# A change to a kernel

A Trainium2 kernel in Tile for eight cores. Each change is traced through the code before it is run; then its result is given, and at the end why.

## The inputs

From the reference program:

~~~python
kernel_name = 'mk_adj_resnorm_d4_adj_r2_817e0f'
~~~

The reference program's inputs, by name, type and shape, before any split over the cores:

~~~text
x: bfloat16 [2048, 256]
adj: bfloat16 [2048, 2048]
L0_gnn_W: bfloat16 [4, 64, 64]
L0_gnn_V: bfloat16 [4, 2, 64, 1]
L0_gnn_enc_bn_gamma: bfloat16 [256]
L0_gnn_enc_bn_beta: bfloat16 [256]
L0_gnn_enc_mlp_W: bfloat16 [256, 256]
L0_gnn_enc_mlp_b: bfloat16 [256]
L0_gnn_enc_mlp_bn_gamma: bfloat16 [256]
L0_gnn_enc_mlp_bn_beta: bfloat16 [256]
L0_gnn_dec_mlp_W: bfloat16 [256, 256]
L0_gnn_dec_mlp_b: bfloat16 [256]
L0_gnn_dec_mlp_bn_gamma: bfloat16 [256]
L0_gnn_dec_mlp_bn_beta: bfloat16 [256]
L1_gnn_W: bfloat16 [256, 256]
L2_gnn_Wq: bfloat16 [256, 256]
L2_gnn_bq: bfloat16 [256]
L2_gnn_Wk: bfloat16 [256, 256]
L2_gnn_bk: bfloat16 [256]
L2_gnn_Wv: bfloat16 [256, 256]
L2_gnn_bv: bfloat16 [256]
L3_gnn_W: bfloat16 [256, 256]
L3_gnn_b: bfloat16 [256]
~~~

## The kernel

This version passes the check below. Parts that the changes do not touch are left out, as marked.

~~~python
import concourse.bass as bass
from concourse import mybir
from concourse.kernels.custom_comms.operand import get_peer_info
from concourse.libnrt import ArmIdentity
from concourse.masks import make_identity
CORES = ("core_a", "core_b", "hbm")
AF = mybir.ActivationFunctionType
OP = mybir.AluOpType
AX = mybir.AxisListType
BF = mybir.dt.bfloat16
F32 = mybir.dt.float32
I32 = mybir.dt.int32
ET = mybir.EngineType
EPS_BN = 1e-6
EPS_LN = 1e-5
EPS_DEG = 1e-8
def input_shard_spec():
    return {"x": (CORES, None), "adj": (CORES, None)}
def kernel(tc, ins, outs):
    nc = tc.nc
    groups = [list(range(8))]
    out = outs[0]
    with tc.sbuf_pool(name="sb", bufs=1) as sb:
        def tile(shape, dt, name, tag=None, bufs=1):
            return sb.tile(shape, dt, name=name, tag=tag or name, bufs=bufs)
        recv = {}
        half = ([128, 8, 256], BF)
        for name, (shape, dt) in dict(
            f2=([128, 8, 256], BF), xw=([128, 8, 2, 4, 66], BF), st1=([128, 8, 12], F32),
            st2=([128, 8, 12], F32), h0=half, h1=half, st3=([128, 8, 12], F32), x10=half, x11=half,
            x2t0=half, x2t1=half, v=([128, 8, 2, 256], BF), x30=half, x31=half, o0=half, o1=half,
        ).items():
            recv[name] = tile(shape, dt, "g_" + name)
        names = list(recv)
        with tc.collective(replica_groups=groups, shared_outs=[t[120:128] if n == "f2" else t[:] for n, t in recv.items()], sems=len(names)) as cc:
            def gather(name, src, pattern="R p f -> S p R f", dst=None):
                sem = cc.sems[names.index(name)]
                dst = recv[name][:] if dst is None else dst
                inc = cc.remote_dma_broadcast_einops(dst, src, remote_sem=sem, repeat=pattern)
                cc.wait_inc(sem, inc, acquire=[dst])
                return recv[name]
            def collect(srcs, dst):
                by_place = {(a.logical, a.pa.rid): a.pa for a in (ArmIdentity(k, n=128) for k in range(128))}
                for arm in tc.SwitchCoreId([ET.Pool, ET.SP], n=128):
                    rank = arm.logical % 8
                    chip = [by_place[arm.logical - rank + r, arm.pa.rid] for r in range(8)]
                    routes = [get_peer_info(pa, chip[0]) for pa in chip]
                    if rank:
                        for name, src in srcs:
                            cc.remote_dma(recv[name][:, rank, :], src, remote_sem=cc.sems[names.index(name)], pid=routes[rank].peer_pid,
                                          routing_id=routes[rank].peer_routing_id, dma_engine_mask=routes[rank].peer_dma_mask)
                    else:
                        for c, (name, src) in enumerate(srcs):
                            nc.sync.dma_start(out=dst[:, c, 0], in_=src)
                        for c, (name, src) in enumerate(srcs):
                            got = recv[name][:, 1:8, :]
                            cc.wait_inc(cc.sems[names.index(name)], sum(bin(p.peer_dma_mask).count("1") for p in routes[1:]), acquire=[got])
                            nc.sync.dma_start(out=dst[:, c, 1:8], in_=got)
            with tc.manual_schedule(engines={ET.PE, ET.DVE, ET.Activation}):
                body(tc, nc, sb, tile, ins, out, gather, recv, collect)
def body(tc, nc, sb, tile, ins, out, gather, recv, collect):
    V, S, PE, G = nc.vector, nc.scalar, nc.tensor, nc.gpsimd
    def ts(out, in0, s1, op0, s2=None, op1=None):
        if op1 is None:
            V.tensor_scalar(out=out, in0=in0, scalar1=s1, scalar2=None, op0=op0)
        else:
            V.tensor_scalar(out=out, in0=in0, scalar1=s1, scalar2=s2, op0=op0, op1=op1)
    def tt(out, a, b, op, eng=None):
        (eng or V).tensor_tensor(out=out, in0=a, in1=b, op=op)
    def stt(out, a, s, b, op0, op1):
        V.scalar_tensor_tensor(out=out, in0=a, scalar=s, in1=b, op0=op0, op1=op1)
    wl = tile([128, 2, 64], BF, "wl")
    nc.scalar.dma_start(out=wl[:], in_=ins["L0_gnn_W"][:, :, :].rearrange("(c h) d e -> (h d) c e", h=2))
    vb = tile([128, 2, 2, 64], BF, "vb")
    for hh, eng in enumerate((nc.sync, nc.scalar)):
        eng.dma_start(out=vb[hh * 64:(hh + 1) * 64].rearrange("p c k e -> p c (k e)"),
                      in_=ins["L0_gnn_V"][:, :, :, :].rearrange("(c t) k d o -> t c (k d o)", t=2)[hh:hh + 1].to_broadcast([64, 2, 128]))
    x = tile([128, 2, 256], BF, "x")
    nc.sync.dma_start(out=x[:], in_=ins["x"][:, :].rearrange("(c p) f -> p c f", p=128))
    adj = tile([128, 2, 2048], BF, "adj")
    for q in range(2):
        nc.sync.dma_start(out=adj[:, :, q * 1024:(q + 1) * 1024], in_=ins["adj"][:, q * 1024:(q + 1) * 1024].rearrange("(c p) j -> p c j", p=128))
    wnames = ["L0_gnn_enc_mlp_W", "L0_gnn_dec_mlp_W", "L1_gnn_W", "L2_gnn_Wq", "L2_gnn_Wk", "L2_gnn_Wv", "L3_gnn_W"]
    vec_names = ["L0_gnn_enc_bn_gamma", "L0_gnn_enc_bn_beta", "L0_gnn_enc_mlp_b", "L0_gnn_enc_mlp_bn_gamma",
                 "L0_gnn_enc_mlp_bn_beta", "L0_gnn_dec_mlp_b", "L0_gnn_dec_mlp_bn_gamma", "L0_gnn_dec_mlp_bn_beta",
                 "L2_gnn_bq"]
    nv = len(vec_names)
    wall = tile([128, len(wnames), 2, 256], BF, "wall")
    wload = {n: wall[:, k] for k, n in enumerate(wnames)}
    vecs = tile([16, 256], BF, "vecs")
    rows = tile([1, 2, 256], BF, "rows")
# ... lines 92 to 96 left out
    S.activation(warm[:], ones[:, 0:2], AF.Sigmoid)
    ident = tile([128, 128], BF, "ident")
    make_identity(nc, ident[:])
    f2g = recv["f2"]
    G.memset(f2g[0:96], 0.0)
    G.memset(f2g[96:120], 0.0)
    bd = tile([128, 2, 128], BF, "bd")
    V.memset(bd[:], 0.0)
    xwo = tile([128, 2, 4, 66], BF, "xwo")
    V.memset(xwo[:, :, :, 64:66], 1.0)
    identf = tile([128, 8], F32, "identf")
    V.tensor_copy(identf[:], ident[:, 120:128])
    onecol = tile([128, 1], F32, "onecol")
    V.tensor_reduce(out=onecol[:], in_=identf[:, 4:8], axis=AX.X, op=OP.add)
    ident2 = tile([128, 128], BF, "ident2")
    ts(ident2[:], ident[:], 2.0, OP.mult)
    with tc.psum_pool(name="psA", bufs=1) as ps:
        def ptile(shape, dt, tag, bufs):
            return ps.tile(shape, dt, name=tag, tag=tag, bufs=bufs)
        def small(shape, dt):
            return ptile(shape, dt, "small", 2)
        def preheat(n):
            hz = small([128, 512], F32)
            for k in range(n):
                PE.matmul(hz[:], lhsT=ones[:], rhs=ones[:].unsqueeze(1).to_broadcast([128, 4, 128]), start=True, stop=True)
        preheat(6)
        px = small([128, 2, 2, 128], BF)
        for fc in range(2):
            for c in range(2):
                PE.transpose(px[:, fc, c, :], x[:, c, fc * 128:(fc + 1) * 128], ident[:])
        xt = tile([128, 2, 256], BF, "xt")
        S.copy(xt[:], px[:].rearrange("p a b c -> p a (b c)"))
        preheat(2)
        wvm = tile([128, 2, 2, 64], F32, "wvm")
        wvr = tile([128, 2, 2], F32, "wvr")
        tt(wvm[:], vb[:], wl[:].unsqueeze(2).to_broadcast([128, 2, 2, 64]), OP.mult)
        V.tensor_reduce(out=wvr[:], in_=wvm[:], axis=AX.X, op=OP.add)
        wvf = wv[:].rearrange("p a k b -> p (a k b)")
# ... lines 135 to 138 left out
        for hh in range(2):
            rws = slice(hh * 64, (hh + 1) * 64)
            o = (1 + hh) * 128 + 124 + hh
            V.tensor_copy(wvf[rws, o:o + 387:386], wvr[rws, :, 0])
        p = small([128, 256], F32)
        for c in range(2):
            PE.matmul(p[:], lhsT=wv[:, c, 0, :], rhs=xt[:, c, :], start=(c == 0), stop=(c == 1))
        f2 = tile([128, 256], BF, "f2")
        ts(f2[:], p[:], onecol[:, 0:1], OP.add)
        gather("f2", f2[120:128], dst=f2g[120:128])
        f1 = tile([128, 4, 256], BF, "f1", "f1")
        for c in range(2):
            p = small([128, 2, 256], F32)
            for hh in range(2):
                PE.matmul(p[:, hh, :], lhsT=wv[:, c, 1 + hh, :], rhs=xt[:, c, :], start=True, stop=True)
            if c == 0:
                tt(f1[:, 0:2, :], p[:], identf[:, 0:2].unsqueeze(2).to_broadcast([128, 2, 256]), OP.add)
            else:
                for hh in range(2):
                    S.activation(f1[:, 2 + hh, :], p[:, hh, :], AF.Identity, bias=identf[:, 2 + hh:3 + hh])
        for hh in range(2):
            rws = slice(hh * 64, (hh + 1) * 64)
            V.tensor_copy(bd[rws, :, hh * 64:(hh + 1) * 64], wl[rws, :, :])
        p = small([128, 2, 2, 128], F32)
        for c in range(2):
            for fc in range(2):
                PE.matmul(p[:, c, fc, :], lhsT=xt[:, fc, c * 128:(c + 1) * 128], rhs=bd[:, fc, :], start=True, stop=True)
        S.copy(xwo[:, :, :, 0:64], p[:].rearrange("p c f (h d) -> p c (f h) d", d=64))
        xwg = gather("xw", xwo[:], pattern="R p c h d -> S p R c h d")
        V.memset(wall[:, :, 0, 0:1], 0.0)
        for n in wnames[:2]:
            nc.sync.dma_start(out=wload[n], in_=ins[n][:, :].rearrange("(c p) f -> p c f", p=128))
        for k, n in enumerate(vec_names):
            nc.sync.dma_start(out=vecs[k:k + 1, :], in_=ins[n][:].unsqueeze(0))
        for n in wnames[2:]:
            nc.sync.dma_start(out=wload[n], in_=ins[n][:, :].rearrange("(c p) f -> p c f", p=128))
        for k, n in enumerate(("L2_gnn_bv", "L3_gnn_b")):
            nc.sync.dma_start(out=rows[:, k, :], in_=ins[n][:].unsqueeze(0))
        adjt = tile([128, 16, 256], BF, "adjt")
        def adj_transpose(q, c, copy):
            p = small([128, 4, 128], BF)
            for k in range(4):
                jc = 4 * q + k
                PE.transpose(p[:, k, :], adj[:, c, jc * 128:(jc + 1) * 128], ident[:])
            copy(adjt[:, 4 * q:4 * q + 4, c * 128:(c + 1) * 128], p[:])
        et = [tile([128, 16, 256], BF, "et%d" % h) for h in range(4)]
        nm01 = tile([128, 16, 256], BF, "nm01")
# ... lines 186 to 189 left out
        def z_group(g):
            h, q = divmod(g, 4)
            z = ptile([128, 4, 256], F32, "z", 2)
            for k in range(4):
                jc = 4 * q + k
                PE.matmul(z[:, k, :], lhsT=f2g[:, jc // 2, (jc % 2) * 128:(jc % 2 + 1) * 128], rhs=f1[:, h, :], start=True, stop=True)
            S.activation(et[h][:, 4 * q:4 * q + 4, :], z[:], AF.Sigmoid)
        def prod(h, q, eng=None):
            sl = slice(4 * q, 4 * q + 4)
            tt(et[h][:, sl, :], et[h][:, sl, :], adjt[:, sl, :], OP.mult, eng)
        def tree(h, n, eng=None):
            if n == 8:
                mx = mxs[h] = tile([128, 8, 256], BF, "mx%d" % h, "mx", 2)
                tt(mx[:], et[h][:, 0:8, :], et[h][:, 8:16, :], OP.max, eng)
            else:
                mx = mxs[h]
                tt(mx[:, 0:n, :], mx[:, 0:n, :], mx[:, n:2 * n, :], OP.max, eng)
        pmx = {}
        def max_transpose(h):
            p = pmx[h] = small([128, 2, 128], BF)
            for c in range(2):
                PE.transpose(p[:, c, :], mxs[h][:, 0, c * 128:(c + 1) * 128], ident[:])
        def max_diag(h):
            nm = tile([128, 2], F32, "nm%d" % h)
            V.tensor_reduce(out=nm[:], in_=pmx[h][:], axis=AX.X, op=OP.max, negate=True)
            for c in range(2):
                ts(dg[h][:, c, :], ident[:], nm[:, c:c + 1], OP.mult, 0.0, OP.min)
            ts(nmax[:, h, :], nm[:], 0.0, OP.min)
        mbs = {}
        def max_bcast_mm(h):
            mbs[h] = small([128, 256], F32)
            PE.matmul(mbs[h][:], lhsT=ones[:], rhs=dg[h][:].rearrange("p c i -> p (c i)"), start=True, stop=True)
        def max_bcast_copy(h):
            mb = tile([128, 256], BF, "mb%d" % h)
            V.tensor_copy(mb[:], mbs[h][:])
            mbs[h] = mb
        def sub(h, q):
            sl = slice(4 * q, 4 * q + 4)
            tt(et[h][:, sl, :], et[h][:, sl, :], mbs[h][:].unsqueeze(1).to_broadcast([128, 4, 256]), OP.add)
        def exp_sb(h, q):
            S.activation(et[h][:, 8 * q:8 * q + 8, :], et[h][:, 8 * q:8 * q + 8, :], AF.Exp)
        def exp_ps(h, q):
            db = dg[h][:].rearrange("p c i -> p (c i)").unsqueeze(1).to_broadcast([128, 2, 256])
            z = ptile([128, 4, 256], F32, "z", 2)
            for k in range(2):
                jc = 4 * q + 2 * k
                PE.matmul(z[:, 2 * k:2 * k + 2, :], lhsT=ident[:], rhs=et[h][:, jc:jc + 2, :], start=True, stop=False)
                PE.matmul(z[:, 2 * k:2 * k + 2, :], lhsT=ones[:], rhs=db, start=False, stop=True)
            S.activation(et[h][:, 4 * q:4 * q + 4, :], z[:], AF.Exp)
        acc, nmx = [], []
        def nonedge(c, qs):
            if 0 in qs:
                nmx.append(ptile([128, 4, 66], F32, "acc", 2))
            for jc in qs:
                PE.matmul(nmx[c][:], lhsT=nm01[:, jc, c * 128:(c + 1) * 128],
                          rhs=xwg[:, jc // 2, jc % 2, :, :].rearrange("p h d -> p (h d)"), start=(jc == 0), stop=(jc == 15))
        def att(h, qs=range(4)):
            for q in qs:
                for c in range(2):
                    if len(acc) <= c:
                        acc.append(ptile([128, 4, 66], F32, "acc", 2))
                    for jc in range(4 * q, 4 * q + 4):
                        PE.matmul(acc[c][:, h, 0:65], lhsT=et[h][:, jc, c * 128:(c + 1) * 128],
                                  rhs=xwg[:, jc // 2, jc % 2, h, 0:65], start=(jc == 0), stop=(jc == 15))
        nmxs = tile([128, 2, 4, 66], F32, "nmxs")
        araw = tile([128, 2, 4, 66], F32, "araw")
        def correct(h):
            for c in range(2):
                stt(araw[:, c, h, 0:65], nmxs[:, c, h, 0:65], wrow[:, h, c:c + 1], acc[c][:, h, 0:65], OP.mult, OP.subtract)
# ... lines 259 to 261 left out
        def finish(h0, h1):
            ts(r[:, :, h0:h1], araw[:, :, h0:h1, 64], -0.5, OP.min)
            V.reciprocal(r[:, :, h0:h1], r[:, :, h0:h1])
            for c in range(2):
                tt(xa[:, c, h0:h1], araw[:, c, h0:h1, 0:64], r[:, c, h0:h1].unsqueeze(2).to_broadcast([128, h1 - h0, 64]), OP.mult)
        def edge_only(h, q, eng=None):
            sl = slice(4 * q, 4 * q + 4)
            tt(et[h][:, sl, :], et[h][:, sl, :], nm01[:, sl, :], OP.mult, eng)
# ... lines 270 to 360 left out
        dd = tile([128, 4], F32, "dd")
# ... lines 362 to 378 left out
    with tc.psum_pool(name="psB", bufs=1, reuse_waits="tile") as ps:
        def small(shape, dt):
            return ps.tile(shape, dt, name="small", tag="small", bufs=4)
        def big(shape, dt):
            return ps.tile(shape, dt, name="big", tag="big", bufs=2)
        def wtile(shape, dt):
            return ps.tile(shape, dt, name="wt", tag="wt", bufs=1)
        hp = ps.tile([128, 512], F32, name="heat", tag="heat", bufs=1)
        def heat(n, gate=None):
            if gate is not None:
                PE.matmul(hp[0:1, 0:8], lhsT=gate.bitcast(BF)[:, 1:2], rhs=adj[:, 0, 0:8], start=True, stop=True)
            for k in range(n):
                PE.matmul(hp[:], lhsT=ident[:], rhs=adj[:, k % 2, 0:512], start=True, stop=True)
        def transposed(n):
            wt = tile([128, 2, 256], BF, "t_" + n)
            p = big([128, 2, 2, 128], BF)
            for a in range(2):
                for b in range(2):
                    PE.transpose(p[:, b, a, :], wload[n][:, a, b * 128:(b + 1) * 128], ident[:])
            S.copy(wt[:], p[:].rearrange("p a b c -> p a (b c)"))
            return wt
        def to_cols(src):
            res = []
            for fc in range(2):
                p = small([128, 2, 128], BF)
                for c in range(2):
                    PE.transpose(p[:, c, :], src[:, c, fc * 128:(fc + 1) * 128], ident[:])
                res.append(p[:].rearrange("p a b -> p (a b)"))
            return res
        def rsqrt_steps(out, var, eps, fold, name):
            n = out.shape[1]
            t = tile([128, 6, n], F32, name + "_rs")
            v, y, f, u, q = (t[:, k, :] for k in range(5))
            return [
                lambda: ts(v, var, eps, OP.add) if isinstance(eps, float) else tt(v, var, eps, OP.add),
                lambda: ts(y.bitcast(I32), v.bitcast(I32), -0.5, OP.mult, float(0x5F1FFFF9), OP.add),
                lambda: tt(u, y, y, OP.mult),
                lambda: ts(f, y, -0.6941095198745708, OP.mult) if fold is None else stt(f, y, -0.6941095198745708, fold, OP.mult, OP.mult),
                lambda: tt(u, u, v, OP.mult),
                lambda: stt(q, u, -3.346113, u, OP.add, OP.mult),
                lambda: stt(q, q, 4.440480, u, OP.add, OP.mult),
                lambda: stt(out, q, -3.533617, f, OP.add, OP.mult),
            ]
        def rsqrt(out, var, eps, fold, name):
            for step in rsqrt_steps(out, var, eps, fold, name):
                step()
# ... lines 425 to 429 left out
        def vec(n):
            return vt[:, :, vec_names.index(n)]
        def bn_send(tag, srcs):
            st = tile([128, 2, 6], F32, "st_" + tag)
            for c in range(2):
                V.bn_stats(st[:, c, :], srcs[c])
            return gather(tag, st[:].rearrange("p a b -> p (a b)"))
        def bn_coef(tag, g, gamma, beta):
            mv = tile([128, 2, 2], F32, "mv_" + tag)
            sc = tile([128, 2], F32, "s_" + tag)
            nmean = tile([128, 2], F32, "nmean_" + tag)
            gv = g[:].rearrange("p r (c k) -> p c r k", c=2)
            for c in range(2):
                V.bn_aggr(mv[:, c, :], gv[:, c])
            if tag == "st3":
                heat(5, mv[:, 1, 1:2])
            steps = rsqrt_steps(sc[:], mv[:, :, 1], EPS_BN, vec(gamma), "bn_" + tag)
            for step in steps[:2]:
                step()
            ts(nmean[:], mv[:, :, 0], -1.0, OP.mult)
            for step in steps[2:]:
                step()
            t = tile([128, 2], F32, "t_" + tag)
            for c in range(2):
                stt(t[:, c:c + 1], nmean[:, c:c + 1], sc[:, c:c + 1], vec(beta)[:, c:c + 1], OP.mult, OP.add)
            return [sc[:, c:c + 1] for c in range(2)], [t[:, c:c + 1] for c in range(2)]
        def affine(dst, src, s, t):
            ts(dst[:, 0, :], src[0], s[0], OP.mult, t[0], OP.add)
            S.activation(dst[:, 1, :], src[1], AF.Identity, bias=t[1], scale=s[1])
        def linear_t(w, src, add=None):
            res = []
            for ec in range(2):
                p = small([128, 256], F32)
                if add is not None:
                    PE.matmul(p[:], lhsT=ident[:], rhs=add[:, ec, :], start=True, stop=False)
                for k in range(2):
                    PE.matmul(p[:], lhsT=w[:, k, ec * 128:(ec + 1) * 128], rhs=src[:, k, :], start=(add is None and k == 0), stop=(k == 1))
                res.append(p)
            return res
        def elu(dst, u, full, b, name):
            m = tile([128, 2, 256], F32, name + "_m", "elu_m", 1)
            e = tile([128, 2, 256], F32, name + "_e", "elu_e", 1)
            d = tile([128, 2, 256], F32, name + "_d", "elu_d", 1)
            if b is None:
                ts(m[:, 0], u[0][:], 0.0, OP.min)
                S.activation(m[:, 1], u[1][:], AF.Relu, scale=-1.0)
                bm = [-1.0, -1.0]
            else:
                ts(m[:, 0], u[0][:], b[0][:, 0:1], OP.add, 0.0, OP.min)
                S.activation(m[:, 1], u[1][:], AF.Relu, bias=b[2][:, 1:2], scale=-1.0)
                bm = [b[1][:, c:c + 1] for c in range(2)]
            heat(4)
            S.activation(e[:, 0], m[:, 0], AF.Exp)
            S.activation(e[:, 1], m[:, 1], AF.Exp, scale=-1.0)
            stt(d[:, 0], full[0][:], bm[0], m[:, 0], OP.add, OP.subtract)
            stt(d[:, 1], full[1][:], bm[1], m[:, 1], OP.add, OP.add)
            for c in range(2):
                tt(dst[:, c], d[:, c], e[:, c], OP.add)
        def bias_cols(n):
            t = tile([128, 2, 2], F32, "b_" + n)
            ts(t[:, 0, :], vec(n), -1.0, OP.add)
            ts(t[:, 1, :], vec(n), -1.0, OP.mult)
            return vec(n), t[:, 0, :], t[:, 1, :]
        xct = to_cols(xa[:].rearrange("p c h d -> p c (h d)"))
        g1 = bn_send("st1", xct)
        wenct = transposed("L0_gnn_enc_mlp_W")
        heat(1)
        p = wtile([128, 2, 128], BF)
        for c in range(2):
            PE.transpose(p[:, c, :], bd[:, c, :], ident[:])
        bdt = tile([128, 2, 128], BF, "bdt")
        S.copy(bdt[:], p[:])
        ts(flag[:], araw[:, :, 0, 64], -0.5, OP.is_lt)
        rp = tile([128, 2, 4], F32, "rp")
        stt(rp[:], r[:], -1.0, flag[:].unsqueeze(2).to_broadcast([128, 2, 4]), OP.mult, OP.mult)
        dfl = tile([128, 2, 128], BF, "dfl")
        for c in range(2):
            ts(dfl[:, c, :], ident[:], flag[:, c:c + 1], OP.mult)
        pf = wtile([128, 256], F32)
        PE.matmul(pf[:], lhsT=ones[:], rhs=dfl[:].rearrange("p c i -> p (c i)"), start=True, stop=True)
        wdect = transposed("L0_gnn_dec_mlp_W")
        heat(1)
        wqt = transposed("L2_gnn_Wq")
        heat(1)
        wkt = transposed("L2_gnn_Wk")
        heat(6)
        ddi = tile([128, 4], F32, "ddi")
        steps = rsqrt_steps(ddi[:], dd[:], 0.0, None, "deg")
        for k in range(8):
            steps[k]()
            if k == 1:
                edge_only(1, 0)
        s1, t1 = bn_coef("st1", g1, "L0_gnn_enc_bn_gamma", "L0_gnn_enc_bn_beta")
        xnt = tile([128, 2, 256], BF, "xnt")
        affine(xnt, xct, s1, t1)
        benc = bias_cols("L0_gnn_enc_mlp_b")
        bdec = bias_cols("L0_gnn_dec_mlp_b")
# ... lines 527 to 533 left out
        hg = []
        for c in range(2):
            p = small([128, 2, 128], BF)
            for fc in range(2):
                PE.transpose(p[:, fc, :], ht[:, fc, c * 128:(c + 1) * 128], ident[:])
            (V.tensor_copy if c else S.copy)(hr[:, c, :], p[:].rearrange("p a b -> p (a b)"))
            hg.append(gather("h%d" % c, hr[:, c, :]))
            if c == 0:
                g2 = bn_send("st2", [ht[:, c, :] for c in range(2)])
        edge_only(1, 3)
        for q in range(4):
            edge_only(3, q)
        w3t = transposed("L3_gnn_W")
        heat(6)
        s2, t2 = bn_coef("st2", g2, "L0_gnn_enc_mlp_bn_gamma", "L0_gnn_enc_mlp_bn_beta")
        t2f = tile([128, 2, 256], F32, "t2f", "f1")
        for c in range(2):
            ts(t2f[:, c, :], pf[:], t2[c], OP.mult)
        di = [ddi[:, k:k + 1] for k in range(4)]
        dsq = tile([128, 4], F32, "dsq")
        tt(dsq[:], dd[:], ddi[:], OP.mult)
        edd = tile([128, 4], F32, "edd")
        ts(edd[:], dd[:], EPS_LN, OP.mult)
        yr = tile([128, 2, 4, 64], BF, "yr")
        ac = [big([128, 4, 64], F32) for c in range(2)]
        for cj in range(2):
            for c in range(2):
                for h in range(4):
                    for rk in range(8):
                        PE.matmul(ac[c][:, h, :], lhsT=et[h][:, 2 * rk + cj, c * 128:(c + 1) * 128],
                                  rhs=hg[cj][:, rk, h * 64:(h + 1) * 64], start=(cj == 0 and rk == 0 and h == 0), stop=(cj == 1 and rk == 7),
                                  skip_group_check=True)
        for c in range(2):
            tt(yr[:, c], ac[c][:], rp[:, c, :].unsqueeze(2).to_broadcast([128, 4, 64]), OP.mult)
        p = to_cols(yr[:].rearrange("p c h d -> p c (h d)"))
        yt = tile([128, 2, 256], BF, "yt")
        u = []
        for c in range(2):
            stt(yt[:, c, :], p[c], s2[c], t2f[:, c, :], OP.mult, OP.add)
            u.append(small([128, 256], F32))
            PE.matmul(u[c][:], lhsT=bdt[:, c, :], rhs=yt[:, c, :], start=True, stop=True)
        yct = tile([128, 2, 256], BF, "yct")
        elu(yct, u, u, None, "elu2")
        u = linear_t(wdect, yct)
        full = linear_t(wdect, yct, yct)
        gt = tile([128, 2, 256], F32, "gt")
        elu(gt, u, full, bdec, "elu3")
        g3 = bn_send("st3", [gt[:, c, :] for c in range(2)])
        heat(5)
        s3, t3 = bn_coef("st3", g3, "L0_gnn_dec_mlp_bn_gamma", "L0_gnn_dec_mlp_bn_beta")
        zt = tile([128, 2, 256], BF, "zt")
        affine(zt, [gt[:, c, :] for c in range(2)], s3, t3)
        pre = []
        for c in range(2):
            p = big([128, 256], F32)
            PE.matmul(p[:], lhsT=ident[:], rhs=x[:, c, :], start=True, stop=False, skip_group_check=True)
            pre.append(p)
        for fc in range(2):
            for c in range(2):
                PE.matmul(pre[c][:, fc * 128:(fc + 1) * 128], lhsT=zt[:, fc, c * 128:(c + 1) * 128], rhs=ident[:],
                          start=False, stop=(fc == 1), skip_group_check=True)
        def ln_stats(pre, eps, fold, name, heat=heat):
            mv = tile([128, 2, 2], F32, name + "_mv")
            st = tile([128, 2, 6], F32, name + "_st")
            y = tile([128, 2], F32, name + "_y")
            for c in range(2):
                V.bn_stats(st[:, c, :], pre[c])
            for c in range(2):
                V.bn_aggr(mv[:, c, :], st[:, c, :])
            heat(dict(ln1=9, ln2=11, ln3=10, ln4=0)[name])
            rsqrt(y[:], mv[:, :, 1], eps, fold, name)
            return [mv[:, c, 0:1] for c in range(2)], y
        def normalize(dst, pre, m, y):
            ts(dst, pre, m, OP.subtract, y, OP.mult)
        m, y = ln_stats([p[:] for p in pre], EPS_LN, ddi[:, 0:2], "ln1")
        x1s = tile([128, 2, 256], BF, "x1s")
        x1g = []
        for c in range(2):
            normalize(x1s[:, c, :], pre[c][:], m[c], y[:, c:c + 1])
            x1g.append(gather("x1%d" % c, x1s[:, c, :]))
        x1q = tile([128, 2, 256], F32, "x1q")
        yq = tile([128, 2], F32, "ln1_yq")
        tt(yq[:], y[:], dd[:, 0:2], OP.mult)
        for c in range(2):
            normalize(x1q[:, c, :], pre[c][:], m[c], yq[:, c:c + 1])
        p = wtile([128, 2, 256], F32)
        for dc in range(2):
            for ec in range(2):
                PE.matmul(p[:, dc, :], lhsT=wqt[:, ec, dc * 128:(dc + 1) * 128], rhs=wkt[:, ec, :], start=(ec == 0), stop=(ec == 1))
        mqk = tile([128, 2, 256], BF, "mqk")
        S.mul(mqk[:], p[:], 1.0 / 16.0)
        bqb = tile([128, 2], BF, "bqb")
        S.copy(bqb[:], vec("L2_gnn_bq"))
        p = wtile([128, 2], F32)
        for kc in range(2):
            for ec in range(2):
                PE.matmul(p[:, kc:kc + 1], lhsT=wkt[:, ec, kc * 128:(kc + 1) * 128], rhs=bqb[:, ec:ec + 1], start=(ec == 0), stop=(ec == 1))
        gb = tile([128, 2], F32, "gb")
        S.mul(gb[:], p[:], 1.0 / 16.0)
        p = wtile([128, 256], F32)
        PE.matmul(p[:], lhsT=ones[0:1, :], rhs=rows[:, 1, :], start=True, stop=True)
        b3b = tile([128, 256], F32, "b3b")
        S.copy(b3b[:], p[:])
        heat(5)
        def adj_times(g, own, name):
            p = [big([128, 256], F32) for fc in range(2)]
            if own is not None:
                for c in range(2):
                    for fc in range(2):
                        PE.matmul(p[fc][:, c * 128:(c + 1) * 128], lhsT=own[:, c, fc * 128:(fc + 1) * 128], rhs=ident[:],
                                  start=(c == 0), stop=False, skip_group_check=True)
            for c in range(2):
                for fc in range(2):
                    for rk in range(8):
                        PE.matmul(p[fc][:], lhsT=g[c][:, rk, fc * 128:(fc + 1) * 128], rhs=adjt[:, 2 * rk + c, :],
                                  start=(own is None and c == 0 and rk == 0), stop=(c == 1 and rk == 7), skip_group_check=True)
            yt = tile([128, 2, 256], BF, name)
            V.tensor_copy(yt[:, 0, :], p[0][:])
            S.copy(yt[:, 1, :], p[1][:])
            return yt
        def linear_r(src, w, add=()):
            ps_ = [small([128, 256], F32) for c in range(2)]
            for c in range(2):
                for k, a in enumerate(add):
                    PE.matmul(ps_[c][:], lhsT=ident[:], rhs=a[:, c, :], start=(k == 0), stop=False)
            for fc in range(2):
                for c in range(2):
                    PE.matmul(ps_[c][:], lhsT=src[:, fc, c * 128:(c + 1) * 128], rhs=w[:, fc, :], start=(fc == 0 and not add), stop=(fc == 1))
            return ps_
        y1t = adj_times(x1g, x1s, "y1t")
        p = linear_r(y1t, wload["L1_gnn_W"])
        pre = tile([128, 2, 256], F32, "pre2")
        for c in range(2):
            stt(pre[:, c, :], p[c][:], 0.0, x1q[:, c, :], OP.max, OP.add)
        m, y = ln_stats([pre[:, c, :] for c in range(2)], edd[:, 0:2], None, "ln2")
        x2b = tile([128, 2, 256], BF, "x2b")
        x2t = tile([128, 2, 2, 128], BF, "x2t")
        x2tg = []
        heat(1)
        for c in range(2):
            normalize(x2b[:, c, :], pre[:, c, :], m[c], y[:, c:c + 1])
            p = small([128, 2, 128], BF)
            for fc in range(2):
                PE.transpose(p[:, fc, :], x2b[:, c, fc * 128:(fc + 1) * 128], ident[:])
            (V.tensor_copy if c else S.copy)(x2t[:, c], p[:])
            if c:
                heat(2)
            x2tg.append(gather("x2t%d" % c, x2t[:, c].rearrange("p a b -> p (a b)")))
        x2 = tile([128, 2, 256], F32, "x2", "gt")
        p = small([128, 2, 256], F32)
        for kc in range(2):
            for c in range(2):
# ... lines 686 to 688 left out
        for c in range(2):
            ts(gtt[:, c, :], p[:, c, :], gb[:, c:c + 1], OP.add)
        p = small([128, 2, 256], F32)
        for c in range(2):
            for fc in range(2):
                PE.matmul(p[:, c, :], lhsT=x2t[:, c, fc, :], rhs=wload["L2_gnn_Wv"][:, fc, :], start=(fc == 0), stop=False)
            PE.matmul(p[:, c, :], lhsT=ones[0:1, :], rhs=rows[:, 0, :], start=False, stop=True)
        vo = tile([128, 2, 256], BF, "vo")
        S.copy(vo[:], p[:])
        vg = gather("v", vo[:], pattern="R p c f -> S p R c f")
        for c in range(2):
            normalize(x2[:, c, :], pre[:, c, :], m[c], y[:, c:c + 1])
    with tc.psum_pool(name="psC", bufs=1, reuse_waits="tile") as ps:
        pt = tile([128, 16, 2, 128], BF, "pt")
        rs = tile([128, 2], F32, "rs")
        pre = tile([128, 2, 256], F32, "pre3", "x1q")
        sps, nms = {}, {}
        prs = [tile([128, 2048], BF, "pr%d" % c, "mx", 2) for c in range(2)]
        rqs = [tile([128, 4], F32, "rq%d" % c) for c in range(2)]
        mqs = [tile([128, 4], F32, "mq%d" % c) for c in range(2)]
        def bias(c, q):
            cj, r4 = divmod(q, 2)
            p = sps[c, q] = ps.tile([128, 512], F32, name="s", tag="s", bufs=7)
            av = adj[:, c, :].rearrange("p (r j i) -> p r j i", j=2, i=128)[:, 4 * r4:4 * r4 + 4, cj, :]
            PE.matmul(p[:], lhsT=ident2[:], rhs=av, start=True, stop=False)
        def score(c, q):
            cj, r4 = divmod(q, 2)
            p = sps[c, q]
            for kc in range(2):
                kv = x2tg[cj][:].rearrange("p r (k i) -> p r k i", k=2)[:, 4 * r4:4 * r4 + 4, kc, :]
                PE.matmul(p[:], lhsT=gtt[:, kc, c * 128:(c + 1) * 128], rhs=kv, start=False, stop=(kc == 1))
            V.tensor_reduce(out=mqs[c][:, q:q + 1], in_=p[:], axis=AX.X, op=OP.max)
        def row_max(c):
            nms[c] = tile([128, 1], F32, "l2nm%d" % c)
            V.tensor_reduce(out=nms[c][:], in_=mqs[c][:], axis=AX.X, op=OP.max, negate=True)
        def soft(c, q):
            S.activation(prs[c][:, q * 512:(q + 1) * 512], sps[c, q][:], AF.Exp, bias=nms[c][:, 0:1], accum_out=rqs[c][:, q:q + 1])
        def flip(c, q, copy):
            p = ps.tile([128, 4, 128], BF, name="tp", tag="s", bufs=7)
            for k in range(4):
                PE.transpose(p[:, k, :], prs[c][:, (4 * q + k) * 128:(4 * q + k + 1) * 128], ident[:])
            copy(pt[:, 4 * q:4 * q + 4, c, :], p[:])
        ops = ps.tile([128, 2, 256], F32, name="o", tag="o", bufs=1)
        op = [ops[:, c, :] for c in range(2)]
        def attend(c, q):
            for k in range(4 * q, 4 * q + 4):
                cj, rk = divmod(k, 8)
                PE.matmul(op[c], lhsT=pt[:, k, c, :], rhs=vg[:, rk, cj, :], start=(k == 0), stop=(k == 15))
        def divide(c):
            V.tensor_reduce(out=rs[:, c:c + 1], in_=rqs[c][:], axis=AX.X, op=OP.add)
            V.reciprocal(rs[:, c:c + 1], rs[:, c:c + 1])
        def residual(c):
            stt(pre[:, c, :], op[c], rs[:, c:c + 1], x2[:, c, :], OP.mult, OP.add)
        for q in range(4):
            bias(0, q)
        for q in range(3):
            bias(1, q)
        for q in range(4):
            score(0, q)
        row_max(0)
        for q in range(3):
            score(1, q)
        for q in range(4):
            soft(0, q)
        bias(1, 3)
        score(1, 3)
        row_max(1)
        for q in range(4):
            soft(1, q)
        for q in range(4):
            flip(0, q, V.tensor_copy)
        divide(0)
        for q in range(4):
            attend(0, q)
        residual(0)
        flip(1, 0, V.tensor_copy)
        flip(1, 1, V.tensor_copy)
        attend(1, 0)
        flip(1, 2, V.tensor_copy)
        attend(1, 1)
        flip(1, 3, V.tensor_copy)
        divide(1)
        attend(1, 2)
        attend(1, 3)
        residual(1)
    with tc.psum_pool(name="psD", bufs=1, reuse_waits="tile") as ps:
        def small(shape, dt):
            return ps.tile(shape, dt, name="small", tag="small", bufs=3)
        def big(shape, dt):
            return ps.tile(shape, dt, name="big", tag="big", bufs=2)
        hp = ps.tile([128, 512], F32, name="heat", tag="heat", bufs=1)
        def heat(n, gate=None):
            if gate is not None:
                PE.matmul(hp[0:1, 0:8], lhsT=gate.bitcast(BF)[:, 1:2], rhs=adj[:, 0, 0:8], start=True, stop=True)
            for k in range(n):
                PE.matmul(hp[:], lhsT=ident[:], rhs=adj[:, k % 2, 0:512], start=True, stop=True)
        m, y = ln_stats([pre[:, c, :] for c in range(2)], EPS_LN, ddi[:, 2:4], "ln3", heat)
        x3s = tile([128, 2, 256], BF, "x3s")
        x3g = []
        for c in range(2):
            normalize(x3s[:, c, :], pre[:, c, :], m[c], y[:, c:c + 1])
            x3g.append(gather("x3%d" % c, x3s[:, c, :]))
        x3q = tile([128, 2, 256], F32, "x3q", "pre2")
        x3h = tile([128, 2, 256], BF, "x3h")
        x3l = tile([128, 2, 256], BF, "x3l")
        yq = tile([128, 2], F32, "ln3_yq")
        tt(yq[:], y[:], dd[:, 2:4], OP.mult)
        heat(6, yq[:, 0:1])
        for c in range(2):
            normalize(x3q[:, c, :], pre[:, c, :], m[c], yq[:, c:c + 1])
            stt(x3q[:, c, :], b3b[:], dsq[:, 2 + c:3 + c], x3q[:, c, :], OP.mult, OP.add)
            V.tensor_copy(x3h[:, c, :], x3q[:, c, :])
            tt(x3l[:, c, :], x3q[:, c, :], x3h[:, c, :], OP.subtract)
        y3t = adj_times(x3g, None, "y3t")
        p = linear_r(y3t, w3t, (x3h, x3l))
        m, y = ln_stats([p[c][:] for c in range(2)], edd[:, 2:4], None, "ln4")
        x4 = tile([128, 2, 256], BF, "x4")
        ov = out[:, :].rearrange("(r c p) f -> p c r f", p=128, c=2)
        for c in range(2):
            normalize(x4[:, c, :], p[c][:], m[c], y[:, c:c + 1])
        collect([("o%d" % c, x4[:, c, :]) for c in range(2)], ov)
~~~

## The check

Each version is built for the chip and then run in the instruction-level simulator with its race detector on. The run must end, and the outputs must be finite and agree with the reference within bounds. A version can fail by a data race, a semaphore race, a deadlock, NaN or inf, wrong values, a read of memory that it has not written, or a refusal by the build. The simulator fills memory that was never written with NaN and refuses most reads of bytes that still belong to an earlier tile. Tile gives a tile its slot at its first write; tiles of one tag take their slots in the order in which the code first writes them, while other ready work may be reordered; a deadlock over slots is found when the kernel is built.

## Change 1, to the kernel above

~~~diff
--- before.py
+++ after.py
@@ -110,6 +110,8 @@
     V.tensor_reduce(out=onecol[:], in_=identf[:, 4:8], axis=AX.X, op=OP.add)
     ident2 = tile([128, 128], BF, "ident2")
     ts(ident2[:], ident[:], 2.0, OP.mult)
+    nmean = tile([128, 128], BF, "nmean")
+    V.memset(nmean[:], -1.0 / 256.0)
     with tc.psum_pool(name="psA", bufs=1) as ps:
         def ptile(shape, dt, tag, bufs):
             return ps.tile(shape, dt, name=tag, tag=tag, bufs=bufs)
@@ -546,6 +548,16 @@
         w3t = transposed("L3_gnn_W")
         heat(6)
         s2, t2 = bn_coef("st2", g2, "L0_gnn_enc_mlp_bn_gamma", "L0_gnn_enc_mlp_bn_beta")
+        w1 = wload["L1_gnn_W"]
+        p = wtile([128, 2, 256], F32)
+        for k in range(2):
+            PE.matmul(p[:, k, :], lhsT=ident[:], rhs=w1[:, k, :], start=True, stop=False)
+            for j in range(2):
+                PE.matmul(p[:, k, :], lhsT=nmean[:], rhs=w1[:, j, :], start=False, stop=(j == 1))
+        w1h = tile([128, 2, 256], BF, "w1h")
+        w1l = tile([128, 2, 256], BF, "w1l")
+        S.copy(w1h[:], p[:])
+        tt(w1l[:], p[:], w1h[:], OP.subtract)
         t2f = tile([128, 2, 256], F32, "t2f", "f1")
         for c in range(2):
             ts(t2f[:, c, :], pf[:], t2[c], OP.mult)
@@ -579,7 +591,12 @@
         gt = tile([128, 2, 256], F32, "gt")
         elu(gt, u, full, bdec, "elu3")
         g3 = bn_send("st3", [gt[:, c, :] for c in range(2)])
-        heat(5)
+        pw = [small([128, 256], F32) for c in range(2)]
+        for c in range(2):
+            for k in range(4):
+                PE.matmul(pw[c][:], lhsT=xt[:, k // 2, c * 128:(c + 1) * 128], rhs=(w1h, w1l)[k % 2][:, k // 2, :],
+                          start=(k == 0), stop=False)
+        heat(2)
         s3, t3 = bn_coef("st3", g3, "L0_gnn_dec_mlp_bn_gamma", "L0_gnn_dec_mlp_bn_beta")
         zt = tile([128, 2, 256], BF, "zt")
         affine(zt, [gt[:, c, :] for c in range(2)], s3, t3)
@@ -592,15 +609,20 @@
             for c in range(2):
                 PE.matmul(pre[c][:, fc * 128:(fc + 1) * 128], lhsT=zt[:, fc, c * 128:(c + 1) * 128], rhs=ident[:],
                           start=False, stop=(fc == 1), skip_group_check=True)
-        def ln_stats(pre, eps, fold, name, heat=heat):
+        for c in range(2):
+            for k in range(4):
+                PE.matmul(pw[c][:], lhsT=zt[:, k // 2, c * 128:(c + 1) * 128], rhs=(w1h, w1l)[k % 2][:, k // 2, :],
+                          start=False, stop=(k == 3))
+        def ln_stats(pre, eps, fold, name, prep=None):
             mv = tile([128, 2, 2], F32, name + "_mv")
             st = tile([128, 2, 6], F32, name + "_st")
             y = tile([128, 2], F32, name + "_y")
             for c in range(2):
+                if prep is not None:
+                    prep(c)
                 V.bn_stats(st[:, c, :], pre[c])
-            for c in range(2):
                 V.bn_aggr(mv[:, c, :], st[:, c, :])
-            heat(dict(ln1=9, ln2=11, ln3=10, ln4=0)[name])
+            heat(dict(ln1=5, ln2=11)[name])
             rsqrt(y[:], mv[:, :, 1], eps, fold, name)
             return [mv[:, c, 0:1] for c in range(2)], y
         def normalize(dst, pre, m, y):
@@ -609,7 +631,10 @@
         x1s = tile([128, 2, 256], BF, "x1s")
         x1g = []
         for c in range(2):
-            normalize(x1s[:, c, :], pre[c][:], m[c], y[:, c:c + 1])
+            if c:
+                S.activation(x1s[:, c, :], pw[c][:], AF.Identity, scale=y[:, c:c + 1])
+            else:
+                ts(x1s[:, c, :], pw[c][:], y[:, c:c + 1], OP.mult)
             x1g.append(gather("x1%d" % c, x1s[:, c, :]))
         x1q = tile([128, 2, 256], F32, "x1q")
         yq = tile([128, 2], F32, "ln1_yq")
@@ -635,37 +660,19 @@
         b3b = tile([128, 256], F32, "b3b")
         S.copy(b3b[:], p[:])
         heat(5)
-        def adj_times(g, own, name):
-            p = [big([128, 256], F32) for fc in range(2)]
-            if own is not None:
-                for c in range(2):
-                    for fc in range(2):
-                        PE.matmul(p[fc][:, c * 128:(c + 1) * 128], lhsT=own[:, c, fc * 128:(fc + 1) * 128], rhs=ident[:],
-                                  start=(c == 0), stop=False, skip_group_check=True)
-            for c in range(2):
-                for fc in range(2):
-                    for rk in range(8):
-                        PE.matmul(p[fc][:], lhsT=g[c][:, rk, fc * 128:(fc + 1) * 128], rhs=adjt[:, 2 * rk + c, :],
-                                  start=(own is None and c == 0 and rk == 0), stop=(c == 1 and rk == 7), skip_group_check=True)
-            yt = tile([128, 2, 256], BF, name)
-            V.tensor_copy(yt[:, 0, :], p[0][:])
-            S.copy(yt[:, 1, :], p[1][:])
-            return yt
-        def linear_r(src, w, add=()):
-            ps_ = [small([128, 256], F32) for c in range(2)]
-            for c in range(2):
-                for k, a in enumerate(add):
-                    PE.matmul(ps_[c][:], lhsT=ident[:], rhs=a[:, c, :], start=(k == 0), stop=False)
-            for fc in range(2):
-                for c in range(2):
-                    PE.matmul(ps_[c][:], lhsT=src[:, fc, c * 128:(c + 1) * 128], rhs=w[:, fc, :], start=(fc == 0 and not add), stop=(fc == 1))
-            return ps_
-        y1t = adj_times(x1g, x1s, "y1t")
-        p = linear_r(y1t, wload["L1_gnn_W"])
+        def adj_block(p, g, c, cj, start=False):
+            for rk in range(8):
+                PE.matmul(p[c][:], lhsT=adjt[:, 2 * rk + cj, c * 128:(c + 1) * 128], rhs=g[cj][:, rk, :],
+                          start=(start and rk == 0), stop=(cj == 1 and rk == 7))
+        p = [big([128, 256], F32) for c in range(2)]
+        for c in range(2):
+            PE.matmul(p[c][:], lhsT=ident[:], rhs=x1s[:, c, :], start=True, stop=False)
+        for cj in range(2):
+            for c in range(2):
+                adj_block(p, x1g, c, cj)
         pre = tile([128, 2, 256], F32, "pre2")
-        for c in range(2):
-            stt(pre[:, c, :], p[c][:], 0.0, x1q[:, c, :], OP.max, OP.add)
-        m, y = ln_stats([pre[:, c, :] for c in range(2)], edd[:, 0:2], None, "ln2")
+        m, y = ln_stats([pre[:, c, :] for c in range(2)], edd[:, 0:2], None, "ln2",
+                        lambda c: stt(pre[:, c, :], p[c][:], 0.0, x1q[:, c, :], OP.max, OP.add))
         x2b = tile([128, 2, 256], BF, "x2b")
         x2t = tile([128, 2, 2, 128], BF, "x2t")
         x2tg = []
@@ -723,11 +730,15 @@
             V.tensor_reduce(out=nms[c][:], in_=mqs[c][:], axis=AX.X, op=OP.max, negate=True)
         def soft(c, q):
             S.activation(prs[c][:, q * 512:(q + 1) * 512], sps[c, q][:], AF.Exp, bias=nms[c][:, 0:1], accum_out=rqs[c][:, q:q + 1])
-        def flip(c, q, copy):
-            p = ps.tile([128, 4, 128], BF, name="tp", tag="s", bufs=7)
+        fps = {}
+        def flip(c, q):
+            if q % 2 == 0:
+                fps[c, q // 2] = ps.tile([128, 2, 4, 128], BF, name="tp", tag="s", bufs=7)
+            p = fps[c, q // 2]
             for k in range(4):
-                PE.transpose(p[:, k, :], prs[c][:, (4 * q + k) * 128:(4 * q + k + 1) * 128], ident[:])
-            copy(pt[:, 4 * q:4 * q + 4, c, :], p[:])
+                PE.transpose(p[:, q % 2, k, :], prs[c][:, (4 * q + k) * 128:(4 * q + k + 1) * 128], ident[:])
+        def unload(c, q):
+            V.tensor_copy(pt[:, 4 * q:4 * q + 4, c, :], fps[c, q // 2][:, q % 2])
         ops = ps.tile([128, 2, 256], F32, name="o", tag="o", bufs=1)
         op = [ops[:, c, :] for c in range(2)]
         def attend(c, q):
@@ -739,6 +750,41 @@
             V.reciprocal(rs[:, c:c + 1], rs[:, c:c + 1])
         def residual(c):
             stt(pre[:, c, :], op[c], rs[:, c:c + 1], x2[:, c, :], OP.mult, OP.add)
+        mv3 = tile([128, 2, 2], F32, "ln3_mv")
+        st3 = tile([128, 2, 6], F32, "ln3_st")
+        y3 = tile([128, 2], F32, "ln3_y")
+        nm3 = tile([128, 2], F32, "ln3_nm")
+        xc = tile([128, 2, 256], BF, "xc")
+        xct = tile([128, 2, 2, 128], BF, "xct3")
+        x3s = tile([128, 2, 256], BF, "x3s")
+        x3g, xws = [], []
+        steps3 = [rsqrt_steps(y3[:, c:c + 1], mv3[:, c, 1:2], EPS_LN, ddi[:, 2 + c:3 + c], "ln3%d" % c) for c in range(2)]
+        def ln3_stats(c):
+            V.bn_stats(st3[:, c, :], pre[:, c, :])
+            V.bn_aggr(mv3[:, c, :], st3[:, c, :])
+            ts(nm3[:, c:c + 1], mv3[:, c, 0:1], -1.0, OP.mult)
+            S.activation(xc[:, c, :], pre[:, c, :], AF.Identity, bias=nm3[:, c:c + 1])
+        def ln3_flip(c):
+            p = ps.tile([128, 2, 128], BF, name="xp", tag="s", bufs=7)
+            for fc in range(2):
+                PE.transpose(p[:, fc, :], xc[:, c, fc * 128:(fc + 1) * 128], ident[:])
+            S.copy(xct[:, c], p[:])
+        def ln3_linear(c):
+            p = ps.tile([128, 256], F32, name="xw", tag="s", bufs=7)
+            for fc in range(2):
+                PE.matmul(p[:], lhsT=xct[:, c, fc, :], rhs=w3t[:, fc, :], start=(fc == 0), stop=(fc == 1))
+            xws.append(p)
+        def ln3_send(c):
+            S.activation(x3s[:, c, :], xws[c][:], AF.Identity, scale=y3[:, c:c + 1])
+            x3g.append(gather("x3%d" % c, x3s[:, c, :]))
+        heats = []
+        def heat(n, gate=None):
+            if not heats:
+                heats.append(ps.tile([128, 512], F32, name="heat", tag="s", bufs=7))
+            if gate is not None:
+                PE.matmul(heats[0][0:1, 0:8], lhsT=gate.bitcast(BF)[:, 1:2], rhs=adj[:, 0, 0:8], start=True, stop=True)
+            for k in range(n):
+                PE.matmul(heats[0][:], lhsT=ident[:], rhs=adj[:, k % 2, 0:512], start=True, stop=True)
         for q in range(4):
             bias(0, q)
         for q in range(3):
@@ -748,62 +794,99 @@
         row_max(0)
         for q in range(3):
             score(1, q)
-        for q in range(4):
-            soft(0, q)
+        soft(0, 0)
+        soft(0, 1)
         bias(1, 3)
+        flip(0, 0)
+        flip(0, 1)
+        unload(0, 0)
+        unload(0, 1)
         score(1, 3)
         row_max(1)
+        soft(0, 2)
+        soft(0, 3)
+        flip(0, 2)
+        attend(0, 0)
+        attend(0, 1)
+        unload(0, 2)
+        flip(0, 3)
+        unload(0, 3)
+        attend(0, 2)
         for q in range(4):
             soft(1, q)
-        for q in range(4):
-            flip(0, q, V.tensor_copy)
         divide(0)
-        for q in range(4):
-            attend(0, q)
+        attend(0, 3)
+        flip(1, 0)
+        flip(1, 1)
+        unload(1, 0)
+        unload(1, 1)
+        attend(1, 0)
         residual(0)
-        flip(1, 0, V.tensor_copy)
-        flip(1, 1, V.tensor_copy)
-        attend(1, 0)
-        flip(1, 2, V.tensor_copy)
+        flip(1, 2)
+        unload(1, 2)
+        ln3_stats(0)
         attend(1, 1)
-        flip(1, 3, V.tensor_copy)
+        flip(1, 3)
+        ln3_flip(0)
+        for step in steps3[0][:4]:
+            step()
+        unload(1, 3)
+        attend(1, 2)
         divide(1)
-        attend(1, 2)
+        for step in steps3[0][4:]:
+            step()
         attend(1, 3)
+        ln3_linear(0)
         residual(1)
-    with tc.psum_pool(name="psD", bufs=1, reuse_waits="tile") as ps:
-        def small(shape, dt):
-            return ps.tile(shape, dt, name="small", tag="small", bufs=3)
-        def big(shape, dt):
-            return ps.tile(shape, dt, name="big", tag="big", bufs=2)
-        hp = ps.tile([128, 512], F32, name="heat", tag="heat", bufs=1)
-        def heat(n, gate=None):
-            if gate is not None:
-                PE.matmul(hp[0:1, 0:8], lhsT=gate.bitcast(BF)[:, 1:2], rhs=adj[:, 0, 0:8], start=True, stop=True)
-            for k in range(n):
-                PE.matmul(hp[:], lhsT=ident[:], rhs=adj[:, k % 2, 0:512], start=True, stop=True)
-        m, y = ln_stats([pre[:, c, :] for c in range(2)], EPS_LN, ddi[:, 2:4], "ln3", heat)
-        x3s = tile([128, 2, 256], BF, "x3s")
-        x3g = []
-        for c in range(2):
-            normalize(x3s[:, c, :], pre[:, c, :], m[c], y[:, c:c + 1])
-            x3g.append(gather("x3%d" % c, x3s[:, c, :]))
+        ln3_send(0)
+        heat(4)
+        ln3_stats(1)
+        ln3_flip(1)
+        for step in steps3[1]:
+            step()
+        ln3_linear(1)
+        heat(4)
+        ln3_send(1)
         x3q = tile([128, 2, 256], F32, "x3q", "pre2")
         x3h = tile([128, 2, 256], BF, "x3h")
         x3l = tile([128, 2, 256], BF, "x3l")
         yq = tile([128, 2], F32, "ln3_yq")
-        tt(yq[:], y[:], dd[:, 2:4], OP.mult)
-        heat(6, yq[:, 0:1])
-        for c in range(2):
-            normalize(x3q[:, c, :], pre[:, c, :], m[c], yq[:, c:c + 1])
+        tt(yq[:], y3[:], dd[:, 2:4], OP.mult)
+        for c in range(2):
+            normalize(x3q[:, c, :], pre[:, c, :], mv3[:, c, 0:1], yq[:, c:c + 1])
             stt(x3q[:, c, :], b3b[:], dsq[:, 2 + c:3 + c], x3q[:, c, :], OP.mult, OP.add)
             V.tensor_copy(x3h[:, c, :], x3q[:, c, :])
             tt(x3l[:, c, :], x3q[:, c, :], x3h[:, c, :], OP.subtract)
-        y3t = adj_times(x3g, None, "y3t")
-        p = linear_r(y3t, w3t, (x3h, x3l))
-        m, y = ln_stats([p[c][:] for c in range(2)], edd[:, 2:4], None, "ln4")
+    with tc.psum_pool(name="psD", bufs=1, reuse_waits="tile") as ps:
+        p = [ps.tile([128, 256], F32, name="big", tag="big", bufs=2) for c in range(2)]
+        for c in range(2):
+            adj_block(p, x3g, c, 0, start=True)
+        for c in range(2):
+            for a in (x3h, x3l):
+                PE.matmul(p[c][:], lhsT=ident[:], rhs=a[:, c, :], start=False, stop=False)
+        for c in range(2):
+            adj_block(p, x3g, c, 1)
         x4 = tile([128, 2, 256], BF, "x4")
+        mv = tile([128, 2, 2], F32, "ln4_mv")
+        st = tile([128, 2, 6], F32, "ln4_st")
+        y = tile([128, 2], F32, "ln4_y")
+        nb = tile([128, 1], F32, "ln4_nb")
+        s0, s1 = (rsqrt_steps(y[:, c:c + 1], mv[:, c, 1:2], edd[:, 2 + c:3 + c], None, "ln4%d" % c) for c in range(2))
+        V.bn_stats(st[:, 0, :], p[0][:])
+        V.bn_aggr(mv[:, 0, :], st[:, 0, :])
+        s0[0]()
+        s0[1]()
+        V.bn_stats(st[:, 1, :], p[1][:])
+        s0[2]()
+        s0[3]()
+        V.bn_aggr(mv[:, 1, :], st[:, 1, :])
+        for k in range(4, 8):
+            s0[k]()
+            s1[k - 4]()
+        ts(nb[:], mv[:, 0, 0:1], -1.0, OP.mult, y[:, 0:1], OP.mult)
+        S.activation(x4[:, 0, :], p[0][:], AF.Identity, bias=nb[:, 0:1], scale=y[:, 0:1])
+        for k in range(4, 8):
+            s1[k]()
+        normalize(x4[:, 1, :], p[1][:], mv[:, 1, 0:1], y[:, 1:2])
         ov = out[:, :].rearrange("(r c p) f -> p c r f", p=128, c=2)
-        for c in range(2):
-            normalize(x4[:, c, :], p[c][:], m[c], y[:, c:c + 1])
         collect([("o%d" % c, x4[:, c, :]) for c in range(2)], ov)
~~~

### Trace

1. The diff in order, without judgement.
 - Setup adds SBUF tile `nmean` [128,128] BF (tag "nmean") and a VectorE memset.
 - psB, after `bn_coef("st2", ...)`: a new `p = wtile([128, 2, 256], F32)` (tag "wt"), six matmuls, then `w1h` and `w1l`; all stand before `t2f`.
 - psB, after `bn_send("st3", ...)`: `pw`, two "small" tiles, eight matmuls, and `heat(2)` for `heat(5)`. Eight more matmuls follow the `pre` sums.
 - `ln_stats` loses its `heat` parameter, gains `prep`, and its dict keeps only ln1 and ln2.
 - `x1s` is now a scaled `pw`.
 - `adj_times` and `linear_r` give way to `adj_block` on two "big" tiles; `stt` for pre2 moves into `prep`.
 - psC: `flip` pairs two quarters in one bank, `unload` copies them, and ln3 helpers plus a lazy `heats` tile share tag "s". The phase order is rewritten.
 - psD keeps two "big" banks and takes an unrolled ln4.

2. `nmean`. `V.memset(nmean[:], -1.0 / 256.0)` writes every byte before the psB matmuls use it as lhsT. -1/256 is a power of two, so bf16 holds it exactly. `bn_coef` has a function-local `nmean` with tile name "nmean_" + tag, so neither the Python name in the body nor the tag is overwritten. The operand is SBUF bf16, matching `w1`.

3. The new "wt" tile. psB defines `ps.tile(shape, dt, name="wt", tag="wt", bufs=1)`: one slot, one bank. The tiles of this tag, in printed order of first write:
 - T1: `p = wtile([128, 2, 128], BF)`, written by two transposes, read by `S.copy(bdt[:], p[:])`.
 - T2: `pf = wtile([128, 256], F32)`, written by `PE.matmul(pf[:], lhsT=ones[:], ...)`.
 - T3 (new): `p = wtile([128, 2, 256], F32)`.
 - T4 onward: the mqk tile, then the gb tile, then the b3b tile.
 T3's size is 2*256*4 = 2048 bytes, exactly one bank, so the shape fits.

4. Question: is T2 finished with when T3 is first written? The readers of `pf` are `for c in range(2): ts(t2f[:, c, :], pf[:], t2[c], OP.mult)`. The diff places T3's matmuls, `S.copy(w1h[:], p[:])` and `tt(w1l[:], p[:], w1h[:], OP.subtract)` above `t2f = tile(...)`. Both printed reads of `pf` therefore come after every use of T3. The name `pf` is the PSUM tile at its printed assignment. Lines 527 to 533 are left out and lie between; no printed line rebinds `pf` or copies it.

5. Question: can the engines pass through this order? The kernel runs under `tc.manual_schedule(engines={ET.PE, ET.DVE, ET.Activation})`, so those three streams keep the written order. With one slot:
 - PE, trip k=0: `PE.matmul(p[:, 0, :], lhsT=ident[:], rhs=w1[:, 0, :], start=True, ...)` is T3's first write. It needs the slot, which is released only after all of T2's accessors, including the `ts` for c=0 and c=1.
 - Activation: `S.copy(w1h[:], p[:])` needs the last matmul of k=1.
 - DVE: `tt(w1l[:], p[:], w1h[:], ...)` needs that copy and those matmuls.
 - DVE, next in stream: `ts(t2f[:, 0, :], pf[:], ...)`, then c=1. The manual schedule keeps DVE's written order, so these do not pass the `tt` in front.
 The cycle is: T3 matmul waits for `ts` c=1; `ts` waits behind `tt`; `tt` waits for the T3 matmul.

6. Could another freedom break the cycle? A second "wt" slot would, but `bufs=1` is printed. `reuse_waits="tile"` alters how reuse is waited for, yet T2 remains accessed after T3 in the code order itself. Even with DVE free to run `ts` early, the slot would be requested at a trace point where T2 still has later accessors; with DVE in written order there is no escape. In the old code T2's two reads precede T4's first write, and that is the order the new block disturbs. This is a closed wait over one PSUM slot.

7. Remaining places: `w1h`/`w1l` operands. `w1` is `wload["L1_gnn_W"]`, filled by the `wnames[2:]` DMA in psA. `tt` takes one PSUM input and one SBUF input, inside VectorE's limit of one PSUM tensor input. The two k groups share a bank but run one after the other: k=0 ends with j=1 before k=1 starts, so `start=True` clears bits of a finished sum only.

8. `pw`. The "small" tag has four slots. `u` and `full` of elu3 fill them; their readers come before `bn_send("st3")`, so `pw` takes the slots of `u`. No printed "small" tile is written between `pw` and the `x1s` reads. `xt[:, fc, c*128:...]` is x transposed with features on partitions, so k//2 pairs feature chunks with `w1h[:, k // 2, :]`. The sum is (x+z)(I - J/256)W, which equals centred rows times W. Whether left-out lines reuse tag "xt" cannot be seen.

9. `adj_block`. lhsT `adjt[:, 2 * rk + cj, c * 128:...]` has source nodes on partitions and target nodes on columns; rhs `g[cj][:, rk, :]` gives [128,256]. The multiplication by W has moved ahead of the adjacency sum, which is linear, and relu stays after it. The stop falls at cj=1, rk=7.

10. psC banks: "s" 7 plus "o" 1 equals 8. Seven score tiles fill "s"; `bias(1,3)` follows `soft(0,0)`, and the first `flip` follows `soft(0,1)`. `flip(0,2)` comes after `soft(0,2)`, whose read frees a slot. A flip tile is 2*4*128*2 = 2048 bytes, one bank. `attend(0,3)` ends op[0] before `attend(1,0)` starts op[1] in the same bank, so the bit clear hits no open sum.

11. ln3 and psD. `ln3_stats(c)` follows `residual(c)`; `ln3_send(c)` follows `ln3_linear(c)` and the steps that write `y3`. `x3q` takes tag "pre2", whose last reads are the x2 normalizes in psB. In psD each bank has `start` only at rk=0 of cj=0 and stops at cj=1, rk=7. These lines add no earlier obstacle.

12. Weighing: steps 4 and 5 give a cycle on every schedule the manual order permits, and it arises at slot allocation, before any number is computed. The only doubt is an unseen line that releases or rebinds `pf` in 527 to 533. The forecast is a deadlock over the single "wt" slot, most likely reported when the kernel is built.

Verdict before the run: it deadlocks (chance of passing: 5 in 100).

### Result

The version deadlocked.

~~~text
concourse.bass_interp.DeadlockException: Deadlock detected!
Tile wt_955 (needed by I-956, InstMatmult from kernel.py::554) is waiting for a slot of tag 'wt' (without tag= or offset=, a tile's tag is its name) of pool 'psB' (bufs=1); all of that tag's slots are held by wt_800.
If the tiles on a line above must be live at the same time, raise bufs= for their tag or give some of them another tag.
Core 0, ins I-957, InstMatmult from kernel.py::556 deadlocked waiting for instruction I-956, InstMatmult from kernel.py::554 to start in instruction I-957
Core 0, ins I-958, InstMatmult from kernel.py::556 deadlocked waiting for instruction I-957, InstMatmult from kernel.py::556 to start in instruction I-958
Core 0, ins I-959, InstMatmult from kernel.py::554 deadlocked waiting for instruction I-958, InstMatmult from kernel.py::556 to start in instruction I-959
Core 0, ins I-960, InstMatmult from kernel.py::556 deadlocked waiting for instruction I-959, InstMatmult from kernel.py::554 to start in instruction I-960
Core 0, ins I-960, InstMatmult from kernel.py::556 deadlocked waiting for instruction I-958, InstMatmult from kernel.py::556 to start in instruction I-960
Core 0, ins I-964, InstTensorCopy from kernel.py::559 deadlocked waiting for instruction I-958, InstMatmult from kernel.py::556 to complete in instruction I-964
Core 0, ins I-964, InstTensorCopy from kernel.py::559 deadlocked waiting for instruction I-961, InstMatmult from kernel.py::556 to complete in instruction I-964
Core 0, ins I-965, InstTensorTensor from kernel.py::69 deadlocked waiting for instruction I-958, InstMatmult from concourse/ke
~~~

## Trying a fix

Steps 4 and 5 found it: wt_955 is T3, held back at the `ident` matmul I-956 by wt_800, which is T2, `pf`, under bufs=1. I-964 and I-965 are the `w1h` copy and `w1l` subtraction. Both `pf` reads must precede T3; no second bank is needed.

~~~diff
--- before.py
+++ after.py
@@ -549,4 +549,7 @@
         heat(6)
         s2, t2 = bn_coef("st2", g2, "L0_gnn_enc_mlp_bn_gamma", "L0_gnn_enc_mlp_bn_beta")
+        t2f = tile([128, 2, 256], F32, "t2f", "f1")
+        for c in range(2):
+            ts(t2f[:, c, :], pf[:], t2[c], OP.mult)
         w1 = wload["L1_gnn_W"]
         p = wtile([128, 2, 256], F32)
@@ -559,7 +562,4 @@
         S.copy(w1h[:], p[:])
         tt(w1l[:], p[:], w1h[:], OP.subtract)
-        t2f = tile([128, 2, 256], F32, "t2f", "f1")
-        for c in range(2):
-            ts(t2f[:, c, :], pf[:], t2[c], OP.mult)
         di = [ddi[:, k:k + 1] for k in range(4)]
         dsq = tile([128, 4], F32, "dsq")
~~~

With both `ts` reads of `pf` in front, the one "wt" slot is released before the first matmul of the new tile, and the next tile, for `mqk`, follows both its readers. The move adds no memory. The TensorE stream now waits there for the gathered "st2", which every core sends earlier, so no cycle arises. The risk left is a hidden fault in the rewritten psC order, where seven "s" banks rotate, or in the numbers; counted by hand, both hold. Chance of passing: 87 in 100.

The patched version passed the check.

The run confirms that reading `pf` first cures the cycle, and that nothing behind it fails the check; it was not run on a chip. The whole change stays. The six new matmuls wait for `t2`, hence for "st2"; with one slot they must do so anywhere below `pf`, since its reads need `t2`. Another place is above the first write of `pf`. A second "wt" slot would not fit: psB already counts 4 + 2 + 1 + 1 = 8 banks.

## Why change 1 failed

With one slot under a tag, every access of the old tile has to be able to run before the new tile's first write. The rule comes from the message, that all of the tag's slots are held, and from `bufs=1` in the code. Before the change the next printed "wt" tile after `pf`, the one for `mqk`, came below the `t2f` reads, and that order kept these lines safe.

On a chip. The build stops while the instructions are being ordered, so no program exists and nothing reaches a chip.

The trace in hindsight. The forecast was right. Steps 4 and 5 decided it, and both hold. Step 8's slot count holds on recount too: elu3's `u` and `full` are two tiles each and fill `bufs=4`, so `pw` takes the slots of `u`. One sentence of step 6 is false: a slot is given at a tile's first write, not at a trace point, so with DVE free to run the `ts` reads early the slot could have been released. It is the manual order that closes the cycle. Step 12's doubt about lines 527 to 533 is settled: the slot was still held. The patched version leaves the lines of steps 7 to 11 as they were and passes, so they meet no obstacle in the simulator.

To carry over. When a new tile joins a tag with `bufs=1` under a manual schedule, look for accesses of the tag's previous tile written below the new tile's first write. One that must wait, through its engine's order or its data, for something that needs the new tile closes a cycle; writing them all above that first write is the simple way to avoid it.
